# A change to a kernel

A Trainium2 kernel in Tile for eight cores. Each change is traced through the code before it is run; then its result is given, and at the end why.

## The inputs

From the reference program:

~~~python
kernel_name = 'mk_vit_tower_d1_tok_img768_r4_74b49c'
~~~

The reference program's inputs, by name, type and shape, before any split over the cores:

~~~text
x: bfloat16 [64, 3, 224, 224]
L0_tok_w_proj: bfloat16 [768, 192]
L0_tok_b_proj: bfloat16 [192]
L0_tok_ln_gamma: bfloat16 [192]
L0_tok_ln_beta: bfloat16 [192]
L0_attn_w_qkv: bfloat16 [192, 576]
L0_attn_w_proj: bfloat16 [192, 192]
L0_attn_b_proj: bfloat16 [192]
L0_ffn_w1: bfloat16 [12, 192]
L0_ffn_w2: bfloat16 [3072, 12]
L0_ffn_w_mfc: bfloat16 [3072, 192]
L0_ffn_w_proj: bfloat16 [192, 3072]
~~~

## The kernel

This version passes the check below. Parts that the changes do not touch are left out, as marked.

~~~python
import concourse.bass as bass
from concourse import mybir
from concourse.kernels.custom_comms.operand import get_peer_info
from concourse.libnrt import PhysicalAddress, logical_to_physical_core_id
F32 = mybir.dt.float32
BF = mybir.dt.bfloat16
HF = mybir.dt.float16
I16 = mybir.dt.int16
U32 = mybir.dt.uint32
A = mybir.AluOpType
AF = mybir.ActivationFunctionType
AX = mybir.AxisListType
PSUM = bass.MemoryType.PSUM
NG = 2
NB = 4
TT = 7
GT = TT * 128
E = 192
NF = 24
NJ = 6
EPS = 1e-5
NTOK = 196.0
KTOP = 768.0
ITERS = 6
TH = 7
TD = 4
def input_shard_spec():
    return {"x": (("core_a", "core_b", "hbm"), None, None, None)}
def kernel(tc, ins, outs):
# ... lines 30 to 32 left out
    V, S, G, P = nc.vector, nc.scalar, nc.gpsimd, nc.tensor
    with (
# ... lines 35 to 40 left out
        tc.tile_pool(name="dram", bufs=1, space=bass.MemoryType.DRAM) as dp,
    ):
        cnt = [0]
        def small(dt=F32):
            cnt[0] += 1
            return ps.tile([128, 512 if dt == F32 else 1024], dt, tag="rot", name=f"sm{cnt[0]}")
        def side(dt=F32):
            cnt[0] += 1
            return pa.tile([128, 512 if dt == F32 else 1024], dt, tag="acc", name=f"sd{cnt[0]}")
        def tiny(dt=F32):
            cnt[0] += 1
            return pk.tile([128, 512 if dt == F32 else 1024], dt, tag="sel", name=f"tn{cnt[0]}")
        table = dp.tile([3072, 2 * E], BF, name="table")
        XR = cp.tile([128, 3 * 10752], BF, name="XR")
        X = XR[0:112, 0:10752].rearrange("p (c f) -> p c f", c=3)
# ... lines 56 to 58 left out
        mT = XR[:, 21504:27648].rearrange("p (t k n) -> p t k n", t=NF, k=2)
        wm = XR[:, 27648:32256].rearrange("p (t e) -> p t e", t=NF)
        wtok = cp.tile([128, 6, E], BF, name="wtok")
        gam = cp.tile([128, E], BF, name="gam")
        bet = cp.tile([128, E], BF, name="bet")
        btok = cp.tile([128, E], BF, name="btok")
        bprj = cp.tile([128, E], BF, name="bprj")
        wqkv = cp.tile([128, 2, 576], BF, name="wqkv")
        wpA = cp.tile([128, E], BF, name="wpA")
        wpB = cp.tile([128, E], BF, name="wpB")
        w1n = cp.tile([12, E], BF, name="w1n")
        w2n = cp.tile([128, 288], BF, name="w2n")
        ids = []
        for dt, nm_ in ((BF, "idb"), (HF, "idh"), (F32, "idf")):
            t = cp.tile([128, 128], dt, name=nm_)
# ... lines 74 to 77 left out
        idb, idh, idf = ids
        epst = cp.tile([128, 1], F32, name="epst")
        V.memset(epst[:], EPS)
        scr = cp.tile([128, 1], F32, name="scr")
        S.activation(out=scr[:], in_=epst[:], func=AF.Sqrt)
# ... lines 83 to 87 left out
        warm = cp.tile([128, 512], BF, name="warm")
        V.memset(warm[:], 0.0)
        wps = pa.tile([128, 512], F32, tag="acc", name="wps")
# ... lines 91 to 109 left out
        ones = cp.tile([128, 128], BF, name="ones")
        G.memset(ones[:], 0.0)
        G.memset(ones[0:1, :], 1.0)
        ohf = cp.tile([128, NB], F32, name="ohf")
        G.memset(ohf[:], 1.0)
        G.affine_select(out=ohf[:], in_=ohf[:], compare_op=A.is_ge, fill=0.0, base=0,
                        pattern=[[-32, NB]], channel_multiplier=1)
        G.affine_select(out=ohf[:], in_=ohf[:], compare_op=A.is_ge, fill=0.0, base=27,
                        pattern=[[32, NB]], channel_multiplier=-1)
        oh = cp.tile([128, NB], HF, name="oh")
        V.tensor_copy(oh[:], ohf[:])
        xTs, yAs, yBs, sxs, pls = [], [], [], [], []
        for g in range(NG):
            t = cp.tile([128, 2, GT], HF, name=f"xT{g}")
            G.memset(t[0:64, 1, :], 0.0)
            xTs.append(t)
            t = cp.tile([128, GT], BF, name=f"yA{g}")
            G.memset(t[:], 0.0)
            yAs.append(t)
            t = cp.tile([128, GT], BF, name=f"yB{g}")
            G.memset(t[:], 0.0)
            yBs.append(t)
            t = cp.tile([128, 2, NB], HF, name=f"sx{g}")
            G.memset(t[:], 0.0)
            sxs.append(t)
            t = cp.tile([128, 2, NB], F32, name=f"pl{g}")
# ... lines 136 to 138 left out
        for i in range(3):
            t = cp.tile([128, 4, 128], BF, name=f"wmt{i}")
            wmts.append(t)
        w1T = cp.tile([128, 2, 8, 12], F32, name="w1T")
        G.memset(w1T[:], 0.0)
        w2b = cp.tile([96, 3, 128], F32, name="w2b")
        wpT = cp.tile([128, NF, E], BF, name="wpT")
        def prep_small():
            t = tiny(BF)
            P.transpose(out=t[:, 0:12], in_=w1n[:, 0:128], identity=idb[0:12, 0:12])
            P.transpose(out=t[:, 12:24], in_=w1n[:, 64:192], identity=idb[0:12, 0:12])
            V.tensor_copy(w1T[:, 0, :, :], t[:, 0:12].unsqueeze(1).broadcast_to([128, 8, 12]))
            V.tensor_copy(w1T[64:128, 1, :, :], t[64:128, 12:24].unsqueeze(1).broadcast_to([64, 8, 12]))
            t = tiny(BF)
            for q in range(3):
                P.transpose(out=t[0:96, q * 128:(q + 1) * 128], in_=w2n[:, q * 96:(q + 1) * 96], identity=idb[:])
            S.copy(w2b[:], t[0:96, 0:384].rearrange("p (q n) -> p q n", q=3))
        def prep_wp():
            for i in range(6):
                t = side(BF)
                for u in range(4):
                    for k in range(2):
                        P.transpose(out=t[:, u * E + k * 64:u * E + k * 64 + 128], in_=wpj[k][:, 4 * i + u, :],
                                    identity=idb[:])
                S.copy(wpT[:, 4 * i:4 * i + 4, :], t[:, 0:768].rearrange("p (t e) -> p t e", t=4))
                if i % 3 == 2:
                    a, b = 4 * i - 8, 4 * i + 4
                    nc.sync.dma_start(out=table[:, E:2 * E].rearrange("(n t) e -> n t e", t=NF)[:, a:b, :],
                                      in_=wpT[:, a:b, :])
                yield
        def prep_mT():
            for i in range(6):
                t = side(BF)
                for u in range(4):
                    for k in range(2):
                        P.transpose(out=t[:, (2 * u + k) * 128:(2 * u + k + 1) * 128],
                                    in_=wm[:, 4 * i + u, k * 64:k * 64 + 128], identity=idb[:])
                eng = V.tensor_copy if i % 2 else S.copy
                eng(mT[:, 4 * i:4 * i + 4, :, :].rearrange("p t k n -> p (t k n)"), t[:])
                yield
        def rstd_of(mv, n, tag):
            sd = wp.tile([128, n], F32, tag=tag + "sd", name=tag + "sd")
            S.activation(out=sd[:], in_=mv[:, :, 1], func=AF.Sqrt, bias=epst[:])
            rs = wp.tile([128, n], F32, tag=tag + "rs", name=tag + "rs")
            V.reciprocal(rs[:], sd[:])
            nm = wp.tile([128, n], F32, tag=tag + "nm", name=tag + "nm")
            V.scalar_tensor_tensor(out=nm[:], in0=mv[:, :, 0], scalar=-1.0, in1=rs[:], op0=A.mult, op1=A.mult)
            return rs, nm
        def stats(src, mv, k):
            st = wp.tile([128, 6], F32, tag="bst", name="bst")
            V.bn_stats(out=st[:], in_=src)
            V.bn_aggr(out=mv[:, k, :], in_=st[:])
        def patches():
            for c in range(3):
                V.tensor_copy(Xp[:, c, :, :].rearrange("p w (y x) -> p w y x", x=16),
                              X[:, c, :].rearrange("p (y w x) -> p w y x", y=16, w=14))
                for h in range(2):
                    k = c * 2 + h
                    for w in range(2):
                        t = small(BF)
                        for t7 in range(TT):
                            P.transpose(out=t[:, t7 * 112:(t7 + 1) * 112],
                                        in_=Xp[:, c, w * 7 + t7, h * 128:(h + 1) * 128], identity=idb[0:112, 0:112])
                        eng = V.tensor_copy if (2 * k + w) % 3 == 0 else S.copy
                        eng(pT[:, k, :, :, w:28:2],
                            t[:, 0:784].rearrange("p (t b j) -> p t b j", t=TT, b=8))
                        wps = side()
                        P.matmul(wps[0:112, :], lhsT=idb[0:112, 0:112], rhs=X[:, c, 0:512], start=True, stop=True)
                        yield
        def tok(g, h, alloc):
            for u in range(4):
                tl = [t for t in (2 * u, 2 * u + 1) if t < TT]
                n = len(tl)
                z = alloc()
                for i, t in enumerate(tl):
                    zo = z[:, i * E:(i + 1) * E]
                    for k in range(6):
                        P.matmul(zo, lhsT=pT[:, k, t, 4 * g:4 * g + 4, :].rearrange("p b j -> p (b j)"),
                                 rhs=wtok[:, k, :], start=(k == 0), stop=False)
                    P.matmul(zo, lhsT=ones[:], rhs=btok[:], start=False, stop=True)
                mv = wp.tile([128, n, 2], F32, tag=f"mvz{n}", name="mvz")
                for i in range(n):
# ... lines 221 to 223 left out
                for i in range(n):
                    S.activation(out=h[:, 2 * u + i, :], in_=z[:, i * E:(i + 1) * E], func=AF.Identity,
                                 scale=rs[:, i:i + 1], bias=nm[:, i:i + 1])
                eng = G if g else V
                eng.tensor_tensor(out=hu, in0=hu, in1=gam[:].unsqueeze(1).broadcast_to([128, n, E]), op=A.mult)
                eng.tensor_tensor(out=hu, in0=hu, in1=bet[:].unsqueeze(1).broadcast_to([128, n, E]), op=A.add)
                yield
        def norm_T(src, xn, xT, alloc):
            for t0, n in ((0, 4), (4, 3)):
                mv = wp.tile([128, n, 2], F32, tag=f"mvn{n}", name="mvn")
                for i in range(n):
                    stats(src[:, t0 + i, :], mv, i)
                rs, nm = rstd_of(mv, n, f"n{n}")
                tp = alloc(HF)
                for i in range(n):
                    if i % 2:
                        S.activation(out=xn[:, t0 + i, :], in_=src[:, t0 + i, :], func=AF.Identity,
                                     scale=rs[:, i:i + 1], bias=nm[:, i:i + 1])
                    else:
                        V.tensor_scalar(out=xn[:, t0 + i, :], in0=src[:, t0 + i, :], scalar1=rs[:, i:i + 1],
                                        scalar2=nm[:, i:i + 1], op0=A.mult, op1=A.add)
                    P.transpose(out=tp[:, i * 128:(i + 1) * 128], in_=xn[:, t0 + i, 0:128], identity=idh[:])
                    P.transpose(out=tp[:, 512 + i * 128:512 + (i + 1) * 128], in_=xn[:, t0 + i, 64:192],
                                identity=idh[:])
                c0, c1 = t0 * 128, (t0 + n) * 128
                S.copy(xT[:, 0, c0:c1], tp[:, 0:n * 128])
                V.tensor_copy(xT[64:128, 1, c0:c1], tp[64:128, 512:512 + n * 128])
                yield
        def toks(xT, kb, b0, nb):
            return xT[:, kb, :].rearrange("p (t b j) -> p t b j", t=TT, b=NB)[:, :, b0:b0 + nb, 0:28]
        def sums(xn, dst, sc, alloc):
            sp = alloc()
            for b, (c0, c1) in enumerate(((0, 128), (64, 192))):
                for t in range(TT):
                    P.matmul(sp[0:c1 - c0, b * NB:(b + 1) * NB], lhsT=xn[:, t, c0:c1], rhs=oh[:],
                             start=(t == 0), stop=(t == TT - 1))
            V.tensor_scalar(out=dst[:, 0, :], in0=sp[:, 0:NB], scalar1=sc, scalar2=None, op0=A.mult)
            V.tensor_scalar(out=dst[64:128, 1, :], in0=sp[64:128, NB:2 * NB], scalar1=sc, scalar2=None, op0=A.mult)
        def attn(g, h, h2, xn, xT):
            def asums():
# ... lines 264 to 266 left out
                for qk in range(2):
                    for kb in range(2):
                        P.matmul(sqk[:, qk * 6:qk * 6 + 4], lhsT=wqkv[:, kb, qk * E:qk * E + 128], rhs=sx[:, kb, :],
                                 start=(kb == 0), stop=(kb == 1))
                for qk in range(2):
                    for pr in range(2):
                        for kb in range(2):
                            P.matmul(sqk[pr * 64:(pr + 1) * 64, qk * 6 + 4:qk * 6 + 6],
                                     lhsT=wqkv[:, kb, qk * E + 128:(qk + 1) * E], rhs=sx[:, kb, 2 * pr:2 * pr + 2],
                                     start=(kb == 0), stop=(kb == 1))
                ssum = wp.tile([128, 2, 6], F32, tag="ssum", name="ssum")
                V.tensor_copy(ssum[:], sqk[:, 0:12].rearrange("p (a i) -> p a i", a=2))
                ssp = wp.tile([128, 6], F32, tag="ssp", name="ssp")
                V.tensor_tensor(out=ssp[:], in0=ssum[:, 0, :], in1=ssum[:, 1, :], op=A.mult)
                return ssp
            def im(ap, i):
                return ap.rearrange("p (t b j) -> p t b j", t=TT, b=2)[:, :, i, :]
            def mm(pr):
                cnt[0] += 1
                qkv = [small() for _ in range(3)]
                for m in (1, 0, 2):
                    for kb in range(2):
                        if pr < 2:
                            P.matmul(qkv[m][:, 0:392], lhsT=wqkv[:, kb, m * E:m * E + 128], rhs=toks(xT, kb, 2 * pr, 2),
                                     start=(kb == 0), stop=(kb == 1))
                        else:
                            for p2 in range(2):
                                P.matmul(qkv[m][p2 * 64:(p2 + 1) * 64, 0:392], lhsT=wqkv[:, kb, m * E + 128:(m + 1) * E],
                                         rhs=toks(xT, kb, 2 * p2, 2), start=(kb == 0), stop=(kb == 1))
                return [t[:, 0:392] for t in qkv]
            def ew1(pr, q, k, v):
                base = 2 * pr
                k2 = wp.tile([128, 392], BF, tag="k2", name="k2")
                jk = wp.tile([128, 392], BF, tag="jk", name="jk")
                for i in range(2):
                    S.activation(out=im(k2[:], i), in_=im(k, i), func=AF.Square,
                                 accum_out=ssq[:, 1, base + i:base + i + 1])
                for i in range(2):
                    S.activation(out=im(jk[:], i), in_=im(q, i), func=AF.Square,
                                 accum_out=ssq[:, 0, base + i:base + i + 1])
                y1 = wp.tile([128, 392], BF, tag="y1", name="y1")
                V.tensor_tensor(out=y1[:], in0=q, in1=k2[:], op=A.mult)
                return y1
            def ew2(pr, v, y1):
                base = 2 * pr
                sl = slice(base, base + 2)
                pp = wp.tile([128, 2, 2], F32, tag="pp", name="pp")
                S.activation(out=pp[:], in_=ssq[:, :, sl], func=AF.Sqrt)
                t1 = wp.tile([128, 2], F32, tag="t1", name="t1")
                V.scalar_tensor_tensor(out=t1[:], in0=pp[:, 0, :], scalar=NTOK, in1=pp[:, 1, :], op0=A.mult, op1=A.mult)
                V.tensor_tensor(out=t1[:], in0=t1[:], in1=ssp[:, sl], op=A.add)
                V.tensor_tensor(out=t1[:], in0=t1[:], in1=pp[:, 1, :], op=A.mult)
                sc = wp.tile([128, 2], F32, tag="sc", name="sc")
                V.reciprocal(sc[:], t1[:])
                vs = wp.tile([128, 392], BF, tag="vs", name="vs")
                for i in range(2):
                    S.activation(out=im(vs[:], i), in_=im(v, i), func=AF.Copy, scale=sc[:, i:i + 1])
                v4 = vs[:].rearrange("p (t b j) -> p t b j", t=TT, b=2)
                y4 = y1[:].rearrange("p (t b j) -> p t b j", t=TT, b=2)
                for p2 in range(2):
                    if pr < 2 and p2:
                        continue
                    r = slice(0, 128) if pr < 2 else slice(p2 * 64, (p2 + 1) * 64)
                    b0 = 2 * pr if pr < 2 else 2 * p2
                    dst = (yA if pr < 2 else yB)[r, :].rearrange("p (t b j) -> p t b j", t=TT, b=NB)
                    V.tensor_tensor(out=dst[:, :, b0:b0 + 2, 0:28], in0=v4[r], in1=y4[r], op=A.mult)
            yA, yB = yAs[g], yBs[g]
            ssq = wp.tile([128, 2, 6], F32, tag="ssq", name="ssq")
# ... lines 335 to 354 left out
            for u in range(4):
                tl = [t for t in (2 * u, 2 * u + 1) if t < TT]
                n = len(tl)
                z = small()
                for i, t in enumerate(tl):
                    zo = z[:, i * E:(i + 1) * E]
                    P.matmul(zo, lhsT=yA[:, t * 128:(t + 1) * 128], rhs=wpA[:], start=True, stop=False)
                    P.matmul(zo, lhsT=yB[:, t * 128:(t + 1) * 128], rhs=wpB[:], start=False, stop=False)
                    if u % 2:
                        P.matmul(zo, lhsT=idh[:], rhs=h[:, t, :], start=False, stop=False)
                    P.matmul(zo, lhsT=ones[:], rhs=bprj[:], start=False, stop=True)
                zv = z[:, 0:n * E].rearrange("p (t e) -> p t e", t=n)
                if u % 2:
                    S.copy(h2[:, 2 * u:2 * u + n, :], zv)
                else:
                    V.tensor_tensor(out=h2[:, 2 * u:2 * u + n, :], in0=zv, in1=h[:, 2 * u:2 * u + n, :], op=A.add)
                yield
        def topk(g, xn, idxl, NI, mkf):
# ... lines 373 to 378 left out
            rl = wp.tile([96, 8, NB], F32, tag="rl", name="rl")
# ... lines 380 to 382 left out
            for q in range(3):
                P.matmul(cps[q * 32:(q + 1) * 32, 0:128], lhsT=rl[:].rearrange("p c b -> p (c b)"), rhs=w2b[:, q, :],
                         start=True, stop=True)
            s12 = wp.tile([96, 2], F32, tag="s12", name="s12")
            jka = wp.tile([96, 128], BF, tag="jka", name="jka")
            S.activation(out=jka[:], in_=cps[0:96, 0:128], func=AF.Copy, accum_out=s12[:, 0:1])
            S.activation(out=jka[:], in_=cps[0:96, 0:128], func=AF.Square, accum_out=s12[:, 1:2])
            ck = wp.tile([96, 128], F32, tag="ck", name="ck")
            V.tensor_tensor(out=ck[:], in0=cps[0:96, 0:128], in1=tbi[:], op=A.add)
            mo = tiny()
            P.matmul(mo[0:96, 0:2], lhsT=bonesf[:], rhs=s12[:], start=True, stop=True)
            yield
            mu = wp.tile([96, 2], F32, tag="mu", name="mu")
            V.tensor_scalar(out=mu[:], in0=mo[0:96, 0:2], scalar1=1.0 / 3072, scalar2=None, op0=A.mult)
            mq = wp.tile([96, 1], F32, tag="mq", name="mq")
            V.scalar_tensor_tensor(out=mq[:], in0=mu[:, 0:1], scalar=-1.0, in1=mu[:, 0:1], op0=A.mult, op1=A.mult)
            vr = wp.tile([96, 1], F32, tag="vr", name="vr")
            V.scalar_tensor_tensor(out=vr[:], in0=mu[:, 1:2], scalar=1.00001, in1=mq[:], op0=A.mult, op1=A.add)
            sd = wp.tile([96, 1], F32, tag="tsd", name="tsd")
            S.activation(out=sd[:], in_=vr[:], func=AF.Sqrt)
            W = wp.tile([96, 1], F32, tag="W", name="W")
            V.tensor_scalar(out=W[:], in0=sd[:], scalar1=2.3105, scalar2=1e-20, op0=A.mult, op1=A.add)
            ks = wp.tile([96, ITERS, TH], F32, tag="ks", name="ks")
            V.tensor_scalar(out=ks[:], in0=cks[:], scalar1=W[:], scalar2=None, op0=A.mult)
            lo = wp.tile([96, 1], F32, tag="lo", name="lo")
            V.scalar_tensor_tensor(out=lo[:], in0=W[:], scalar=-0.25003, in1=mu[:, 0:1], op0=A.mult, op1=A.add)
            th = wp.tile([96, TH], F32, tag="th", name="th")
            V.tensor_scalar(out=th[:], in0=ks[:, 0, :], scalar1=lo[:], scalar2=None, op0=A.add)
            jnk = wp.tile([96, 128], BF, tag="jnk", name="jnk")
            step = None
            for it in range(ITERS):
                last = it == ITERS - 1
                cn = wp.tile([96, TH], BF, tag="cn", name="cn")
                for k in range(TD, TH):
                    with nc.allow_low_precision(reason="integers up to 128 are exact in bf16"):
                        S.activation(out=jka[:], in_=ck[:], func=AF.Sign, scale=-1.0, bias=th[:, k:k + 1],
                                     accum_out=cn[:, k:k + 1])
                for k in range(TD):
# ... lines 421 to 423 left out
                P.matmul(cs[0:96, 0:TD], lhsT=bones[:].rearrange("p t b -> p (t b)"), rhs=cn[:, 0:TD],
                         start=True, stop=True)
                P.matmul(cs[0:96, TD:TH], lhsT=nbones[:], rhs=cn[:, TD:TH], start=True, stop=True)
                if step is not None:
                    lo2 = wp.tile([96, 1], F32, tag="lo", name="lo")
# ... lines 429 to 431 left out
                if not last:
                    bs = wp.tile([96, TH], F32, tag="bs", name="bs")
                    V.tensor_scalar(out=bs[:], in0=ks[:, it + 1, :], scalar1=lo[:], scalar2=None, op0=A.add)
                yield
                ix = wp.tile([96, 1], F32, tag="ix", name="ix")
                jn2 = wp.tile([96, TH], F32, tag="jn2", name="jn2")
                V.scalar_tensor_tensor(out=jn2[:], in0=cs[0:96, 0:TH], scalar=1.0, in1=kth[:], op0=A.mult, op1=A.is_ge,
                                       accum_out=ix[:])
                if not last:
                    th = wp.tile([96, TH], F32, tag="th", name="th")
                    V.scalar_tensor_tensor(out=th[:], in0=ks[:, it, 0:1].broadcast_to([96, TH]), scalar=ix[:], in1=bs[:],
                                           op0=A.mult, op1=A.add)
                else:
                    lo2 = wp.tile([96, 1], F32, tag="lo", name="lo")
# ... lines 446 to 448 left out
            mk = wp.tile([96, 128], BF, tag="mk", name="mk")
            V.tensor_scalar(out=mk[:], in0=ck[:], scalar1=lo[:], scalar2=None, op0=A.is_ge)
            mp = tiny()
            P.matmul(mp[:, 0:100], lhsT=mk[:], rhs=crh[:], start=True, stop=True)
            rk = mp[:, 128:224]
            P.matmul(rk, lhsT=mk[:], rhs=tri[:], start=True, stop=False)
            rc = wp.tile([128, NB], BF, tag="rc", name="rc")
            V.tensor_copy(rc[:], mp[:, 96:100])
            P.matmul(rk, lhsT=lst[:], rhs=rc[:].unsqueeze(1).broadcast_to([128, NF, NB]), start=False, stop=True)
            mkT = wp.tile([128, 96], BF, tag="mkT", name="mkT")
            S.copy(mkT[:], mp[:, 0:96])
            yield
            if mkf is not None:
                V.scalar_tensor_tensor(out=mkf[:], in0=rk, scalar=KTOP - 0.5, in1=mkT[:], op0=A.is_lt, op1=A.mult)
            p1 = wp.tile([128, NF, NI], I16, tag=f"p1{NI}", name="p1")
            V.scalar_tensor_tensor(out=p1[:], in0=rk.rearrange("p (t b) -> p t b", b=NB)[:, :, 0:NI], scalar=32.0,
                                   in1=mkT[:].rearrange("p (t b) -> p t b", b=NB)[:, :, 0:NI], op0=A.add, op1=A.mult)
            ai = wp.tile([128, NF * NI, 2], I16, tag=f"ai{NI}", name="ai")
            V.tensor_scalar(out=ai[:], in0=p1[:].rearrange("p t b -> p (t b)").unsqueeze(2).broadcast_to([128, NF * NI, 2]),
                            scalar1=31, scalar2=None, op0=A.bitwise_and)
            bi = wp.tile([128, NF, NI], I16, tag=f"bi{NI}", name="bi")
            V.tensor_scalar(out=bi[:], in0=p1[:], scalar1=5, scalar2=None, op0=A.logical_shift_right)
            lp = tiny()
            H = NF // 2
            for hf in range(2):
                Boh = wp.tile([128, H, 24, NI], HF, tag=f"Boh{hf}{NI}", name="Boh", bufs=1)
                Aoh = wp.tile([128, H * NI, 32], HF, tag=f"Aoh{hf}{NI}", name="Aoh", bufs=1)
# ... lines 476 to 487 left out
            yield
            lv = lp[:, 0:24 * NI].rearrange("p (q j i) -> p q j i", q=4, j=NJ)
            for i in range(NI):
                for q in range(4):
                    src = lv[i * 32:(i + 1) * 32, q, :, i]
                    dst = idxl[q * 32:(q + 1) * 32, i, :]
                    V.tensor_scalar(out=dst, in0=src, scalar1=1536.0, scalar2=None, op0=A.add)
            yield
        def gather(g, idxl, pr):
            for j in range(NJ):
                gt = gp.tile([128, 2, 2 * E], BF, tag="G", name="G", bufs=14)
                for i in range(2):
                    G.indirect_dma_start(out=gt[:, i, :], out_offset=None, in_=table[:, :],
                                         in_offset=bass.IndirectOffsetOnAxis(ap=idxl[:, 2 * pr + i, j:j + 1], axis=0))
                yield gt
        def ffn_init(pr, h2):
            acc = [pa.tile([128, 512], F32, tag="acc", name=f"acc{k}") for k in range(2)]
            for k in range(2):
                for c in range(4):
                    b = 2 * pr + c % 2
                    t0 = 4 * (c // 2) + 2 * k
                    n = min(2, TT - t0)
                    P.matmul(acc[k][c * 32:(c + 1) * 32, 0:n * E], lhsT=idh[:, b * 32:(b + 1) * 32],
                             rhs=h2[:, t0:t0 + n, :].rearrange("p t e -> p (t e)"),
                             start=True, stop=False, skip_group_check=True, tile_position=(0, c * 32))
            return acc
        def ffn_proj(acc, hid, ws, last):
            for u in range(4):
                for c in range(4):
                    i, t7 = c % 2, 4 * (c // 2) + u
                    if t7 >= TT:
                        continue
                    P.matmul(acc[u // 2][c * 32:c * 32 + 28, (u % 2) * E:(u % 2 + 1) * E],
                             lhsT=hid[:, i, t7 * 28:(t7 + 1) * 28], rhs=ws[i],
                             start=False, stop=last, skip_group_check=True, tile_position=(0, c * 32))
        def ffn_out(acc, O):
            V.tensor_copy(O[:, 0:2 * E], acc[0][:, 0:2 * E])
            S.copy(O[0:64, 2 * E:4 * E], acc[1][0:64, 0:2 * E])
            S.copy(O[64:128, 2 * E:3 * E], acc[1][64:128, 0:E])
        def ffn(pr, h2, xT, gts, O):
            acc = ffn_init(pr, h2)
            for j in range(NJ):
                gt = gts[j]
                wmt = wmts[j % 3]
                t = small(BF)
                for k in range(2):
                    for i in range(2):
                        P.transpose(out=t[:, (2 * k + i) * 128:(2 * k + i + 1) * 128], in_=gt[:, i, 64 * k:64 * k + 128],
                                    identity=idb[:])
                V.tensor_copy(wmt[:].rearrange("p k f -> p (k f)"), t[:, 0:512])
                hid = wp.tile([128, 2, 196], BF, tag="hid", name="hid")
                f = small()
                for i in range(2):
                    for kb in range(2):
                        P.matmul(f[:, i * 196:(i + 1) * 196], lhsT=wmt[:, 2 * kb + i, :],
                                 rhs=toks(xT, kb, 2 * pr + i, 1)[:, :, 0, :], start=(kb == 0), stop=(kb == 1))
                S.activation(out=hid[:].rearrange("p i n -> p (i n)"), in_=f[:, 0:392], func=AF.Relu)
                ffn_proj(acc, hid, [gt[:, i, E:2 * E] for i in range(2)], j == NJ - 1)
            ffn_out(acc, O)
            yield
        def ffn_dense(pr, h2, xT, mkf, O):
            acc = ffn_init(pr, h2)
            mk = mkf[:].rearrange("p (t b) -> p t b", b=NB)
            for t in range(NF):
                f = small()
                for kb in range(2):
                    P.matmul(f[:, 0:392], lhsT=mT[:, t, kb, :], rhs=toks(xT, kb, 2 * pr, 2), start=(kb == 0), stop=(kb == 1))
                hid = wp.tile([128, 2, 196], BF, tag="hid", name="hid")
                fv = f[:, 0:392].rearrange("p (t b j) -> p t b j", t=TT, b=2)
                hv = hid[:].rearrange("p b (t j) -> p t b j", t=TT)
                S.activation(out=hv[:, :, 0, :], in_=fv[:, :, 0, :], func=AF.Relu, scale=mk[:, t, 2 * pr:2 * pr + 1])
                V.tensor_scalar(out=hv[:, :, 1, :], in0=fv[:, :, 1, :], scalar1=0.0, scalar2=mk[:, t, 2 * pr + 1:2 * pr + 2],
                                op0=A.max, op1=A.mult)
                ffn_proj(acc, hid, [wpT[:, t, :]] * 2, t == NF - 1)
            ffn_out(acc, O)
            yield
        def run(*gens):
            gens = list(gens)
            while gens:
                for ge in list(gens):
                    try:
                        next(ge)
                    except StopIteration:
                        gens.remove(ge)
        recv = XR[0:112, 0:7 * NG * TT * E].rearrange("p (r g f) -> p r g f", r=7, g=NG)
        ov = out[:, :, :].rearrange("(r g i) (q t) e -> (i q) r g (t e)", g=NG, i=NB, t=TT)
        st = []
        for g in range(NG):
            d = dict(h=gp.tile([128, TT, E], HF, tag="h", name="h"), h2=gp.tile([128, TT, E], HF, tag="h2", name="h2"),
                     xn=gp.tile([128, TT, E], HF, tag="xn", name="xn"), xm=gp.tile([128, TT, E], HF, tag="xm", name="xm"),
                     idxl=gp.tile([128, NB, NJ], U32, tag="idxl", name="idxl"),
                     O=[gp.tile([128, 4 * E], BF, tag=f"O{pr}", name="O") for pr in range(2)])
            st.append(d)
        def front1(g, alloc):
            d = st[g]
            yield from tok(g, d["h"], alloc)
            yield from norm_T(d["h"], d["xn"], xTs[g], alloc)
        def front2(g):
            d = st[g]
            yield from attn(g, d["h"], d["h2"], d["xn"], xTs[g])
            yield from norm_T(d["h2"], d["xm"], xTs[g], small)
        HW = (4 * E, 3 * E)
        def phys(arm, r):
            lg = arm.logical - arm.logical % 8 + r
            return PhysicalAddress.from_phys(logical_to_physical_core_id(lg, arm.node_id_4), node_id=arm.node_id_4)
        def deliver(cc, k, g, imgs, first):
            for arm in tc.SwitchCoreId([mybir.EngineType.Pool, mybir.EngineType.SP], n=512):
                rank = arm.logical % 8
                O = st[g]["O"]
                i0, i1 = imgs[0], imgs[-1] + 1
                if rank == 0:
                    if first:
                        cc.wait_entry_barrier(synchronizes=[recv])
                    for i in imgs:
                        for c in range(2):
                            nc.sync.dma_start(out=ov[i * 28:(i + 1) * 28, 0, g, c * 768:c * 768 + HW[c]],
                                              in_=O[i // 2][c * 64 + i % 2 * 32:c * 64 + i % 2 * 32 + 28, 0:HW[c]])
                    tot = 2 * len(imgs) * sum(bin(get_peer_info(phys(arm, r), arm.pa).peer_dma_mask).count("1")
                                          for r in range(1, 8))
                    cc.wait_inc(cc.sems[k], tot, acquire=[recv[i0 * 28:i1 * 28, :, g, :]])
                    nc.sync.dma_start(out=ov[i0 * 28:i1 * 28, 1:8, g, :], in_=recv[i0 * 28:i1 * 28, :, g, :])
                else:
                    dst = phys(arm, 0)
                    pi = get_peer_info(arm.pa, dst)
                    for i in imgs:
                        for c in range(2):
                            cc.remote_dma(recv[i * 28:(i + 1) * 28, rank - 1, g, c * 768:c * 768 + HW[c]],
                                          O[i // 2][c * 64 + i % 2 * 32:c * 64 + i % 2 * 32 + 28, 0:HW[c]],
                                          remote_sem=cc.sems[k], pid=dst.pnc, routing_id=dst.rid,
                                          dma_engine_mask=pi.peer_dma_mask)
        run(patches())
        run(front1(0, small))
        def later(n, ge):
            for _ in range(n):
                yield
            yield from ge
        run(front2(0), later(2, front1(1, side)))
        pb4 = cp.tile([96, NB], F32, name="pb4")
        V.tensor_reduce(out=pb4[:], in_=idf[0:96, 0:96].rearrange("p (t b) -> p b t", b=NB), axis=AX.X, op=A.add)
        bones = cp.tile([96, 24, NB], BF, name="bones")
        G.tensor_copy(bones[:], pb4[:].unsqueeze(1).broadcast_to([96, 24, NB]))
        crh = cp.tile([96, 100], BF, name="crh")
        G.tensor_copy(crh[:, 0:96], idf[0:96, 0:96])
        G.tensor_copy(crh[:, 96:100], pb4[:])
        tri = cp.tile([96, 96], BF, name="tri")
        G.affine_select(out=tri[:], in_=bones[:].rearrange("p t b -> p (t b)"), compare_op=A.is_gt, fill=0.0, base=0,
                        pattern=[[1, 96]], channel_multiplier=-1)
        lst = cp.tile([128, 128], BF, name="lst")
        G.memset(lst[:], 1.0)
        G.affine_select(out=lst[:], in_=lst[:], compare_op=A.is_gt, fill=0.0, base=0,
                        pattern=[[1, 128]], channel_multiplier=-1)
        pc8 = cp.tile([96, 8], F32, name="pc8")
        V.tensor_reduce(out=pc8[:], in_=idf[0:96, 0:96].rearrange("p (c j) -> p c j", j=12), axis=AX.X, op=A.add)
        kmask = cp.tile([96, 8, NB], F32, name="kmask")
        G.tensor_copy(kmask[:], pc8[:].unsqueeze(2).broadcast_to([96, 8, NB]))
        io7 = cp.tile([96, TH], F32, name="io7")
        G.iota(io7[:], pattern=[[1, TH]], base=1, channel_multiplier=0, allow_small_or_imprecise_dtypes=True)
        cks = cp.tile([96, ITERS, TH], F32, name="cks")
        for it in range(ITERS):
            G.tensor_scalar(out=cks[:, it, :], in0=io7[:], scalar1=1.0 / (TH + 1) ** (it + 1), scalar2=None, op0=A.mult)
        kth = cp.tile([96, TH], F32, name="kth")
        G.memset(kth[:, 0:TD], KTOP - 0.5)
        G.memset(kth[:, TD:TH], KTOP - 0.5 - 1536.0)
        nbones = cp.tile([96, 96], BF, name="nbones")
        G.tensor_scalar(out=nbones[:], in0=bones[:].rearrange("p t b -> p (t b)"), scalar1=-0.5, scalar2=None, op0=A.mult)
        bonesf = cp.tile([96, 96], F32, name="bonesf")
        G.tensor_copy(bonesf[:], bones[:].rearrange("p t b -> p (t b)"))
        tbi = cp.tile([96, 128], F32, name="tbi")
        G.iota(tbi[:], pattern=[[96, 128]], base=0, channel_multiplier=1, allow_small_or_imprecise_dtypes=True)
        G.tensor_scalar(out=tbi[:], in0=tbi[:], scalar1=-1e-25, scalar2=None, op0=A.mult)
        ioA = cp.tile([128, 32], I16, name="ioA")
        G.iota(ioA[:], pattern=[[1, 32]], base=0, channel_multiplier=0)
        ioB = cp.tile([128, 24, NB], I16, name="ioB")
        G.iota(ioB[:], pattern=[[1, 24], [0, NB]], base=1, channel_multiplier=0)
        fid = cp.tile([128, NF, NB], HF, name="fid")
        fidf = cp.tile([128, NF, NB], F32, name="fidf")
        G.iota(fidf[:], pattern=[[1, NF], [0, NB]], base=-1536, channel_multiplier=NF, allow_small_or_imprecise_dtypes=True)
        G.tensor_copy(fid[:], fidf[:])
        prep_small()
        for k in range(2):
            nc.sync.dma_start(out=XR[:, k * 3072:(k + 1) * 3072], in_=ins["L0_ffn_w_proj"][64 * k:64 * k + 128, :])
        nc.sync.dma_start(out=wm[:, :, :], in_=ins["L0_ffn_w_mfc"][:, :].rearrange("(n t) e -> n t e", t=NF))
        run(topk(0, st[0]["xm"], st[0]["idxl"], 4, None))
        run(prep_wp())
        run(prep_mT())
        g0 = [*gather(0, st[0]["idxl"], 0), *gather(0, st[0]["idxl"], 1)]
        run(front2(1))
        mkf = cp.tile([128, 96], F32, name="mkf")
        run(topk(1, st[1]["xm"], st[1]["idxl"], 2, mkf))
        for pr in range(2):
            run(ffn(pr, st[0]["h2"], xTs[0], g0[pr * NJ:(pr + 1) * NJ], st[0]["O"][pr]))
        with tc.collective(replica_groups=[list(range(8))], shared_outs=[recv], sems=3) as cc:
            deliver(cc, 0, 0, (0, 1, 2, 3), True)
            g1 = list(gather(1, st[1]["idxl"], 0))
            run(ffn_dense(1, st[1]["h2"], xTs[1], mkf, st[1]["O"][1]))
            deliver(cc, 1, 1, (2, 3), False)
            run(ffn(0, st[1]["h2"], xTs[1], g1, st[1]["O"][0]))
            deliver(cc, 2, 1, (0, 1), False)
~~~

## The check

Each version is built for the chip and then run in the instruction-level simulator with its race detector on. The run must end, and the outputs must be finite and agree with the reference within bounds. A version can fail by a data race, a semaphore race, a deadlock, NaN or inf, wrong values, a read of memory that it has not written, or a refusal by the build. The simulator fills memory that was never written with NaN and refuses most reads of bytes that still belong to an earlier tile. Tile gives a tile its slot at its first write; tiles of one tag take their slots in the order in which the code first writes them, while other ready work may be reordered; a deadlock over slots is found when the kernel is built. The race detector takes semaphore waits and drains, with what follows from them, as order. Queue order serves between TensorE's matmuls and transposes, except in the row-tile case below; on another engine it does not order a compute instruction's write after an earlier compute instruction's read, whatever the distance. It also counts as data races, when nothing orders them, two engines on one PSUM bank and 32-partition quadrant, reads included; two matmuls from different row tiles of one tiling mode into one bank and quadrant; and two Pool instructions in which different Q7 cores both read or both write the same 16 partitions, the cores being counted from each operand's start partition. A wait on an engine's compute instruction covers its earlier compute instructions. Most reads of SBUF or PSUM bytes last written under another tensor's name are refused, padding included.

## Change 1, to the kernel above

~~~diff
--- before.py
+++ after.py
@@ -493,73 +493,72 @@
                     dst = idxl[q * 32:(q + 1) * 32, i, :]
                     V.tensor_scalar(out=dst, in0=src, scalar1=1536.0, scalar2=None, op0=A.add)
             yield
-        def gather(g, idxl, pr):
+        def gather(idxl, imgs):
+            n = len(imgs)
             for j in range(NJ):
-                gt = gp.tile([128, 2, 2 * E], BF, tag="G", name="G", bufs=14)
-                for i in range(2):
+                gt = gp.tile([128, n, 2 * E], BF, tag=f"G{n}", name="G", bufs=14 if n == 2 else NJ)
+                for i, b in enumerate(imgs):
                     G.indirect_dma_start(out=gt[:, i, :], out_offset=None, in_=table[:, :],
-                                         in_offset=bass.IndirectOffsetOnAxis(ap=idxl[:, 2 * pr + i, j:j + 1], axis=0))
+                                         in_offset=bass.IndirectOffsetOnAxis(ap=idxl[:, b, j:j + 1], axis=0))
                 yield gt
-        def ffn_init(pr, h2):
-            acc = [pa.tile([128, 512], F32, tag="acc", name=f"acc{k}") for k in range(2)]
-            for k in range(2):
-                for c in range(4):
-                    b = 2 * pr + c % 2
-                    t0 = 4 * (c // 2) + 2 * k
-                    n = min(2, TT - t0)
-                    P.matmul(acc[k][c * 32:(c + 1) * 32, 0:n * E], lhsT=idh[:, b * 32:(b + 1) * 32],
-                             rhs=h2[:, t0:t0 + n, :].rearrange("p t e -> p (t e)"),
-                             start=True, stop=False, skip_group_check=True, tile_position=(0, c * 32))
+        def place(imgs):
+            if len(imgs) == 2:
+                return [(c, c % 2, 4 * (c // 2) + u, u // 2, u % 2) for u in range(4) for c in range(4)
+                        if 4 * (c // 2) + u < TT]
+            return [(c, 0, 2 * c + u, 0, u) for u in range(2) for c in range(4) if 2 * c + u < TT]
+        def ffn_init(imgs, h2):
+            acc = [pa.tile([128, 512], F32, tag="acc", name=f"acc{k}") for k in range(len(imgs))]
+            for c, i, t7, k, u in place(imgs):
+                P.matmul(acc[k][c * 32:(c + 1) * 32, u * E:(u + 1) * E], lhsT=idh[:, imgs[i] * 32:(imgs[i] + 1) * 32],
+                         rhs=h2[:, t7, :], start=True, stop=False, skip_group_check=True, tile_position=(0, c * 32))
             return acc
-        def ffn_proj(acc, hid, ws, last):
-            for u in range(4):
-                for c in range(4):
-                    i, t7 = c % 2, 4 * (c // 2) + u
-                    if t7 >= TT:
-                        continue
-                    P.matmul(acc[u // 2][c * 32:c * 32 + 28, (u % 2) * E:(u % 2 + 1) * E],
-                             lhsT=hid[:, i, t7 * 28:(t7 + 1) * 28], rhs=ws[i],
-                             start=False, stop=last, skip_group_check=True, tile_position=(0, c * 32))
-        def ffn_out(acc, O):
+        def ffn_proj(imgs, acc, hid, ws, last):
+            for c, i, t7, k, u in place(imgs):
+                P.matmul(acc[k][c * 32:c * 32 + 28, u * E:(u + 1) * E], lhsT=hid[:, i, t7 * 28:(t7 + 1) * 28], rhs=ws[i],
+                         start=False, stop=last, skip_group_check=True, tile_position=(0, c * 32))
+        def ffn_out(imgs, acc, O):
             V.tensor_copy(O[:, 0:2 * E], acc[0][:, 0:2 * E])
-            S.copy(O[0:64, 2 * E:4 * E], acc[1][0:64, 0:2 * E])
-            S.copy(O[64:128, 2 * E:3 * E], acc[1][64:128, 0:E])
-        def ffn(pr, h2, xT, gts, O):
-            acc = ffn_init(pr, h2)
+            if len(imgs) == 2:
+                S.copy(O[0:64, 2 * E:4 * E], acc[1][0:64, 0:2 * E])
+                S.copy(O[64:128, 2 * E:3 * E], acc[1][64:128, 0:E])
+        def ffn(imgs, h2, xT, gts, O):
+            n = len(imgs)
+            acc = ffn_init(imgs, h2)
             for j in range(NJ):
                 gt = gts[j]
                 wmt = wmts[j % 3]
                 t = small(BF)
                 for k in range(2):
-                    for i in range(2):
-                        P.transpose(out=t[:, (2 * k + i) * 128:(2 * k + i + 1) * 128], in_=gt[:, i, 64 * k:64 * k + 128],
+                    for i in range(n):
+                        P.transpose(out=t[:, (n * k + i) * 128:(n * k + i + 1) * 128], in_=gt[:, i, 64 * k:64 * k + 128],
                                     identity=idb[:])
-                V.tensor_copy(wmt[:].rearrange("p k f -> p (k f)"), t[:, 0:512])
-                hid = wp.tile([128, 2, 196], BF, tag="hid", name="hid")
+                V.tensor_copy(wmt[:, 0:2 * n, :].rearrange("p k f -> p (k f)"), t[:, 0:n * 256])
+                hid = wp.tile([128, n, 196], BF, tag=f"hid{n}", name="hid")
                 f = small()
-                for i in range(2):
+                for i in range(n):
                     for kb in range(2):
-                        P.matmul(f[:, i * 196:(i + 1) * 196], lhsT=wmt[:, 2 * kb + i, :],
-                                 rhs=toks(xT, kb, 2 * pr + i, 1)[:, :, 0, :], start=(kb == 0), stop=(kb == 1))
-                S.activation(out=hid[:].rearrange("p i n -> p (i n)"), in_=f[:, 0:392], func=AF.Relu)
-                ffn_proj(acc, hid, [gt[:, i, E:2 * E] for i in range(2)], j == NJ - 1)
-            ffn_out(acc, O)
-            yield
-        def ffn_dense(pr, h2, xT, mkf, O):
-            acc = ffn_init(pr, h2)
+                        P.matmul(f[:, i * 196:(i + 1) * 196], lhsT=wmt[:, n * kb + i, :],
+                                 rhs=toks(xT, kb, imgs[i], 1)[:, :, 0, :], start=(kb == 0), stop=(kb == 1))
+                S.activation(out=hid[:].rearrange("p i n -> p (i n)"), in_=f[:, 0:n * 196], func=AF.Relu)
+                ffn_proj(imgs, acc, hid, [gt[:, i, E:2 * E] for i in range(n)], j == NJ - 1)
+            ffn_out(imgs, acc, O)
+            yield
+        def ffn_dense(b, h2, xT, mkf, O):
+            acc = ffn_init([b], h2)
             mk = mkf[:].rearrange("p (t b) -> p t b", b=NB)
-            for t in range(NF):
+            for t in range(0, NF, 2):
                 f = small()
-                for kb in range(2):
-                    P.matmul(f[:, 0:392], lhsT=mT[:, t, kb, :], rhs=toks(xT, kb, 2 * pr, 2), start=(kb == 0), stop=(kb == 1))
-                hid = wp.tile([128, 2, 196], BF, tag="hid", name="hid")
-                fv = f[:, 0:392].rearrange("p (t b j) -> p t b j", t=TT, b=2)
-                hv = hid[:].rearrange("p b (t j) -> p t b j", t=TT)
-                S.activation(out=hv[:, :, 0, :], in_=fv[:, :, 0, :], func=AF.Relu, scale=mk[:, t, 2 * pr:2 * pr + 1])
-                V.tensor_scalar(out=hv[:, :, 1, :], in0=fv[:, :, 1, :], scalar1=0.0, scalar2=mk[:, t, 2 * pr + 1:2 * pr + 2],
+                hid = wp.tile([128, 2, 196], BF, tag="hid2", name="hid")
+                for u in range(2):
+                    for kb in range(2):
+                        P.matmul(f[:, u * 196:(u + 1) * 196], lhsT=mT[:, t + u, kb, :], rhs=toks(xT, kb, b, 1)[:, :, 0, :],
+                                 start=(kb == 0), stop=(kb == 1))
+                S.activation(out=hid[:, 0, :], in_=f[:, 0:196], func=AF.Relu, scale=mk[:, t, b:b + 1])
+                V.tensor_scalar(out=hid[:, 1, :], in0=f[:, 196:392], scalar1=0.0, scalar2=mk[:, t + 1, b:b + 1],
                                 op0=A.max, op1=A.mult)
-                ffn_proj(acc, hid, [wpT[:, t, :]] * 2, t == NF - 1)
-            ffn_out(acc, O)
+                for u in range(2):
+                    ffn_proj([b], acc, hid[:, u:u + 1, :], [wpT[:, t + u, :]], t + u == NF - 1)
+            ffn_out([b], acc, O)
             yield
         def run(*gens):
             gens = list(gens)
@@ -571,12 +570,13 @@
                         gens.remove(ge)
         recv = XR[0:112, 0:7 * NG * TT * E].rearrange("p (r g f) -> p r g f", r=7, g=NG)
         ov = out[:, :, :].rearrange("(r g i) (q t) e -> (i q) r g (t e)", g=NG, i=NB, t=TT)
+        UNITS = (((0, 1), (2, 3)), ((3,), (0, 1), (2,)))
         st = []
         for g in range(NG):
             d = dict(h=gp.tile([128, TT, E], HF, tag="h", name="h"), h2=gp.tile([128, TT, E], HF, tag="h2", name="h2"),
                      xn=gp.tile([128, TT, E], HF, tag="xn", name="xn"), xm=gp.tile([128, TT, E], HF, tag="xm", name="xm"),
                      idxl=gp.tile([128, NB, NJ], U32, tag="idxl", name="idxl"),
-                     O=[gp.tile([128, 4 * E], BF, tag=f"O{pr}", name="O") for pr in range(2)])
+                     O={u: gp.tile([128, 2 * len(u) * E], BF, tag=f"O{u[0]}", name="O") for u in UNITS[g]})
             st.append(d)
         def front1(g, alloc):
             d = st[g]
@@ -586,33 +586,34 @@
             d = st[g]
             yield from attn(g, d["h"], d["h2"], d["xn"], xTs[g])
             yield from norm_T(d["h2"], d["xm"], xTs[g], small)
-        HW = (4 * E, 3 * E)
         def phys(arm, r):
             lg = arm.logical - arm.logical % 8 + r
             return PhysicalAddress.from_phys(logical_to_physical_core_id(lg, arm.node_id_4), node_id=arm.node_id_4)
-        def deliver(cc, k, g, imgs, first):
+        def pieces(unit):
+            n = len(unit)
+            w = 2 * n * E
+            return [(b, (c * n + i) * 32, c * w, min(w, TT * E - c * w)) for i, b in enumerate(unit) for c in range(4 // n)]
+        def deliver(cc, k, g, units, first):
+            imgs = sorted(b for u in units for b in u)
+            i0, i1 = imgs[0], imgs[-1] + 1
             for arm in tc.SwitchCoreId([mybir.EngineType.Pool, mybir.EngineType.SP], n=512):
                 rank = arm.logical % 8
-                O = st[g]["O"]
-                i0, i1 = imgs[0], imgs[-1] + 1
                 if rank == 0:
                     if first:
                         cc.wait_entry_barrier(synchronizes=[recv])
-                    for i in imgs:
-                        for c in range(2):
-                            nc.sync.dma_start(out=ov[i * 28:(i + 1) * 28, 0, g, c * 768:c * 768 + HW[c]],
-                                              in_=O[i // 2][c * 64 + i % 2 * 32:c * 64 + i % 2 * 32 + 28, 0:HW[c]])
-                    tot = 2 * len(imgs) * sum(bin(get_peer_info(phys(arm, r), arm.pa).peer_dma_mask).count("1")
-                                          for r in range(1, 8))
+                    for u in units:
+                        for b, p0, c0, w in pieces(u):
+                            nc.sync.dma_start(out=ov[b * 28:(b + 1) * 28, 0, g, c0:c0 + w], in_=st[g]["O"][u][p0:p0 + 28, 0:w])
+                    np_ = sum(len(pieces(u)) for u in units)
+                    tot = np_ * sum(bin(get_peer_info(phys(arm, r), arm.pa).peer_dma_mask).count("1") for r in range(1, 8))
                     cc.wait_inc(cc.sems[k], tot, acquire=[recv[i0 * 28:i1 * 28, :, g, :]])
                     nc.sync.dma_start(out=ov[i0 * 28:i1 * 28, 1:8, g, :], in_=recv[i0 * 28:i1 * 28, :, g, :])
                 else:
                     dst = phys(arm, 0)
                     pi = get_peer_info(arm.pa, dst)
-                    for i in imgs:
-                        for c in range(2):
-                            cc.remote_dma(recv[i * 28:(i + 1) * 28, rank - 1, g, c * 768:c * 768 + HW[c]],
-                                          O[i // 2][c * 64 + i % 2 * 32:c * 64 + i % 2 * 32 + 28, 0:HW[c]],
+                    for u in units:
+                        for b, p0, c0, w in pieces(u):
+                            cc.remote_dma(recv[b * 28:(b + 1) * 28, rank - 1, g, c0:c0 + w], st[g]["O"][u][p0:p0 + 28, 0:w],
                                           remote_sem=cc.sems[k], pid=dst.pnc, routing_id=dst.rid,
                                           dma_engine_mask=pi.peer_dma_mask)
         run(patches())
@@ -670,16 +671,19 @@
         run(topk(0, st[0]["xm"], st[0]["idxl"], 4, None))
         run(prep_wp())
         run(prep_mT())
-        g0 = [*gather(0, st[0]["idxl"], 0), *gather(0, st[0]["idxl"], 1)]
+        g0 = {u: list(gather(st[0]["idxl"], u)) for u in UNITS[0]}
         run(front2(1))
         mkf = cp.tile([128, 96], F32, name="mkf")
-        run(topk(1, st[1]["xm"], st[1]["idxl"], 2, mkf))
-        for pr in range(2):
-            run(ffn(pr, st[0]["h2"], xTs[0], g0[pr * NJ:(pr + 1) * NJ], st[0]["O"][pr]))
-        with tc.collective(replica_groups=[list(range(8))], shared_outs=[recv], sems=3) as cc:
-            deliver(cc, 0, 0, (0, 1, 2, 3), True)
-            g1 = list(gather(1, st[1]["idxl"], 0))
-            run(ffn_dense(1, st[1]["h2"], xTs[1], mkf, st[1]["O"][1]))
-            deliver(cc, 1, 1, (2, 3), False)
-            run(ffn(0, st[1]["h2"], xTs[1], g1, st[1]["O"][0]))
-            deliver(cc, 2, 1, (0, 1), False)
+        run(topk(1, st[1]["xm"], st[1]["idxl"], 3, mkf))
+        for u in UNITS[0]:
+            run(ffn(u, st[0]["h2"], xTs[0], g0[u], st[0]["O"][u]))
+        with tc.collective(replica_groups=[list(range(8))], shared_outs=[recv], sems=4) as cc:
+            deliver(cc, 0, 0, UNITS[0], True)
+            g1 = {u: list(gather(st[1]["idxl"], u)) for u in UNITS[1][1:]}
+            for k, u in enumerate(UNITS[1]):
+                O = st[1]["O"][u]
+                if k == 0:
+                    run(ffn_dense(u[0], st[1]["h2"], xTs[1], mkf, O))
+                else:
+                    run(ffn(u, st[1]["h2"], xTs[1], g1[u], O))
+                deliver(cc, k + 1, 1, (u,), False)
~~~

### Trace

1. The hunks in order.
- `gather(idxl, imgs)`: tag `G2` keeps 14 slots, new tag `G1` has NJ = 6 slots of [128, 1, 384] BF.
- `place(imgs)`: a new table of (c, i, t7, k, u), that is quadrant, image, token tile, accumulator and column half.
- `ffn_init`: one `start=True` matmul per token tile in place of one per (k, c). `acc` holds `len(imgs)` PSUM tiles of tag `acc`.
- `ffn_proj` walks `place`. `ffn_out` always copies `acc[0][:, 0:2 * E]` and copies `acc[1]` only for two images.
- `ffn`: n images, tags `hid1` and `hid2`, part of `wmt`. `ffn_dense`: one image, two neuron tiles per trip.
- `UNITS` and the `O` dict: tags `O0`, `O2`, `O3`.
- `pieces` and `deliver`: new slices and totals. `sems=4`.
- The tail: `topk(1, ..., 3, mkf)`, `g0` and `g1` dicts, three units for group 1.

2. `gather`. For `u = (0, 1)`, `idxl[:, b, j:j + 1]` reads b = 0 and 1; the passing code read `2 * pr + i`, the same numbers. Slots of `G2`: g0 takes 12, and group 1's unit (0, 1) takes 6 more, so 4 wait for releases by group 0's `ffn`. Those readers are written before `g1` is gathered and do not depend on it. `G1` takes 6 tiles of its 6 slots. No cycle appears here.

3. Who writes the indices for group 1? `topk` with NI = 3 runs `for i in range(NI)` and writes `idxl[..., i, :]` for i = 0, 1, 2. `UNITS[1][1:]` is (0, 1) and (2,), so only those are read; image 3 goes through the mask. The source `lv[i * 32:(i + 1) * 32]` ends at partition 96, which fits. The matmuls that fill `lp` are in the part left out and are not judged.

4. `place` for two images: u = 0..3 and c = 0..3, with t7 = 4·(c // 2) + u. First entry (0, 0, 0, 0, 0); a middle one, c = 2, u = 1: (2, 0, 5, 0, 1); at u = 3 only c = 0 and 1 stay, because 4 + 3 = 7 is not below TT = 7. For one image: t7 = 2c + u; u = 0 gives t7 = 0, 2, 4, 6; u = 1 gives 1, 3, 5, and c = 3 is dropped since 7 is not below 7. The tiles are each named once.

5. `ffn_init` in two-image form. The removed code issued a single `start=True` for `0:n * E` in each quadrant of each `acc[k]`. Now, for quadrant c = 0 of `acc[0]`, the writes are
`acc[0][0:32, 0:192]` with `start=True` (u = 0), then `acc[0][0:32, 192:384]` with `start=True` (u = 1).
Does the second disturb the first? A [128, 512] F32 tile is one 2 KiB bank. The Trainium skill's PSUM page says a first matmul clears the written bits of the whole bank over the quadrants that it writes, leaving data. So after u = 1, columns 0:192 have clear bits and still hold h2.
The first `ffn_proj` at u = 0 has `start=False`; with the bit clear it overwrites. The h2 addend is lost for tiles 0, 2, 4 and others paired with a later start. Tile 6 keeps its h2, since nothing else starts in its bank and quadrant. `skip_group_check=True` silences the check on groups. Swapping the two starts would only move the loss to the other half. This gives finite wrong values, seen when outputs are compared.

6. `ffn_out` for two images: `acc[0][:, 0:2 * E]` has all four quadrants and both halves written (t7 = 0, 1, 4, 5). `acc[1][0:64, 0:384]` holds tiles 2 and 3; `acc[1][64:128, 0:192]` holds tile 6. The reads match the writes exactly.

7. `ffn_out` for one image: the same line
`V.tensor_copy(O[:, 0:2 * E], acc[0][:, 0:2 * E])`
reads partitions 0..127, columns 0..383. Are all of these written? By step 4, c = 3 has only u = 0, so `ffn_init` writes `acc[0][96:128, 0:192]` and never `acc[0][96:128, 192:384]`. `ffn_proj` uses the same `place` and writes 96:124, columns 0:192. A start clears bits, not data, so it supplies no bytes there. No memset or other writer of this tile exists.
The block at partitions 96..127, columns 192..383 therefore belongs to whatever held the slot before. Tag `acc` was used earlier by `wps`, the `side` tiles and the two-image `acc` tiles, so the bytes lie under another tensor's name, or were never written. The simulator refuses such a read in the first case; in the second it has filled the bytes with NaN.
`pieces` never sends that block (c = 3 gives w = min(384, 1344 − 1152) = 192), but the copy reads it all the same.

8. When is step 7 met? Every core runs `ffn_dense(3, ...)`, whose `ffn_out([b], acc, O)` makes this copy, on every schedule; unit (2,) repeats it. The group 0 `ffn` calls before it are of two-image form and raise nothing while they run.

9. `ffn` with n = 1: transposes fill `t[:, 0:256]`, `wmt[:, 0:2, :]` takes them, and lhsT uses `wmt[:, kb, :]`, so what is read was written. With n = 2 the indices equal the old ones. `hid{n}` is written whole.

10. `ffn_dense`: trips t = 0, 2, ..., 22. `f[:, 0:196]` and `f[:, 196:392]` are closed groups in turn, so the second start harms nothing. ScalarE reads one half and VectorE the other, as the old code also had two engines reading one `f`; Tile serializes same-bank pairs within a tensor. `mT[:, t + u]` and `wpT[:, t + u]` reach 23. `last` is true at t + u = 23.

11. `deliver`: for unit (0, 1), p0 = (2c + i)·32 and w = 768 then 576, equal to the old slices. Group 0: 8 pieces, the old 2·4. Unit (3,): 4 pieces of widths 384, 384, 384, 192, summing to 1344. Semaphores 0..3 are used once each under `sems=4`. The acquired ranges are images 3, 0–1 and 2, which are disjoint.

12. Space: `G1` adds 6·768 = 4608 bytes, and `O3` and `hid1` add little. Pool depths are in lines left out, so no total can be formed.

13. Weighing. Two faults are certain on every schedule: the lost h2 of step 5, which shows only when outputs are compared, and the read of unwritten PSUM in step 7, which stops the run at the copy itself. The second is met first, so the forecast is a refused read in the one-image `ffn_out`, with wrong values behind it.

Verdict before the run: it reads memory that it has not written, or goes out of bounds (chance of passing: 2 in 100).

### Result

The version read memory that it had not written, or went out of bounds.

~~~text
concourse.bass_interp.WorkerFailure: Worker process crashed during simulation: 1 (exit code 1), 2 (exit code 1), 3 (exit code 1), 4 (exit code 1), 5 (exit code 1), 6 (exit code 1), 7 (exit code 1), 8 (exit code 1)
Worker 1 raised RuntimeError: Attempt to read data for psum tensor acc0_6624 (id: 138) accessed memory that's potentially conflicting with
- sd82_1355 (line 49, id: 80)
(The other workers' errors are in this exception's `raised`, and on stderr.)
~~~

## Trying a fix

Step 7 found it: `acc0_6624` is a one-image accumulator, and `sd82_1355` is the earlier tile of tag `acc` whose bytes still fill partitions 96..127, columns 192..383. The copy must skip that block. Step 5's paired starts also need one start per bank and quadrant.

~~~diff
--- before.py
+++ after.py
@@ -510,6 +510,10 @@
             acc = [pa.tile([128, 512], F32, tag="acc", name=f"acc{k}") for k in range(len(imgs))]
             for c, i, t7, k, u in place(imgs):
-                P.matmul(acc[k][c * 32:(c + 1) * 32, u * E:(u + 1) * E], lhsT=idh[:, imgs[i] * 32:(imgs[i] + 1) * 32],
-                         rhs=h2[:, t7, :], start=True, stop=False, skip_group_check=True, tile_position=(0, c * 32))
+                if u:
+                    continue
+                n = min(2, TT - t7)
+                P.matmul(acc[k][c * 32:(c + 1) * 32, 0:n * E], lhsT=idh[:, imgs[i] * 32:(imgs[i] + 1) * 32],
+                         rhs=h2[:, t7:t7 + n, :].rearrange("p t e -> p (t e)"),
+                         start=True, stop=False, skip_group_check=True, tile_position=(0, c * 32))
             return acc
         def ffn_proj(imgs, acc, hid, ws, last):
@@ -518,6 +522,9 @@
                          start=False, stop=last, skip_group_check=True, tile_position=(0, c * 32))
         def ffn_out(imgs, acc, O):
-            V.tensor_copy(O[:, 0:2 * E], acc[0][:, 0:2 * E])
-            if len(imgs) == 2:
+            if len(imgs) == 1:
+                V.tensor_copy(O[0:96, 0:2 * E], acc[0][0:96, 0:2 * E])
+                V.tensor_copy(O[96:128, 0:E], acc[0][96:128, 0:E])
+            else:
+                V.tensor_copy(O[:, 0:2 * E], acc[0][:, 0:2 * E])
                 S.copy(O[0:64, 2 * E:4 * E], acc[1][0:64, 0:2 * E])
                 S.copy(O[64:128, 2 * E:3 * E], acc[1][64:128, 0:E])
~~~

Each bank and quadrant now gets one start covering both its token tiles, so every later product adds onto h2, and the one-image copies read only written columns. `pieces` sends 192 columns from partition 96, so the skipped part of `O` is never read. No tile or count changes. The remaining risk is a fault hidden so far, in the index lines left out for three images or in the new deliveries; it appears small. Chance of passing: 90 in 100.

The patched version passed the check.

The pass confirms the two edits together: the refused read is gone and the values agree (the patched version was not run on a chip). No run tested either edit alone. The patch cures the fault and keeps the regrouping, at the price of a second VectorE copy per one-image unit. "covering both its token tiles" is false for tile 6, whose quadrant holds one tile (`n = 1`). Two-image `ffn_out` already reads only written blocks.

## Why change 1 failed

Most reads of SBUF or PSUM bytes last written under another tensor's name are refused. That rule comes from the check. Before the change, quadrants c = 2 and 3 put tiles 4 and 5 into `acc[0]`, so both halves were written. By the Trainium skill's PSUM page, a start clears the written bits of its bank and quadrants; the old one start per `acc[k]` and c protected h2. On a chip the stale read alone would harm nothing by the code: `pieces` sends 192 columns for c = 3.

The trace in hindsight. Step 7 decided it, with step 4's dropped c = 3, u = 1; step 8 placed it, likely rightly, in `ffn_dense`, though the message names only the tensor. One detail of step 5 is false: the loss covers "tiles 0, 2, 4 and others paired with a later start", but in both forms only 0, 2 and 4 have a later start in their bank and quadrant. The lost h2 never showed, because the failing run ended before any outputs were compared. The patched version lacks that fault, since one start spans every tile of its bank and quadrant. The message settles step 7's doubt: the bytes belonged to a `side` tile. Steps 3 and 12 left `lp` and the pool depths open, as those lines are left out; the patched version passed with both unchanged.

To carry over. When a tiled loop is regrouped so that the ragged last tile falls in another quadrant or column half, list which blocks of the PSUM accumulator are still written and compare them with every copy that evacuates it. Count the starts in each bank and quadrant as well.
